# A change to a kernel

A Trainium2 kernel in Tile. Each change is traced through the code before it is run; then its result is given, and at the end why.

## The inputs

The reference program's inputs, by name, type and shape:

~~~text
x: float32 [4, 512, 512]
ctx_2048: float32 [4, 512, 512]
mask_BxS2_bk0: bool [4, 512]
L0_attn_q_w: float32 [512, 512]
L0_attn_q_b: float32 [512]
L0_attn_kv_w: float32 [1024, 512]
L0_attn_kv_b: float32 [1024]
L0_attn_o_w: float32 [512, 512]
L0_xattn_gamma: float32 []
L0_ffn_w_gate: float32 [2048, 512]
L0_ffn_w_up: float32 [2048, 512]
L0_ffn_w_down: float32 [512, 2048]
L1_attn_Wqkv: float32 [512, 1536]
L1_attn_bqkv: float32 [1536]
L1_attn_Wo: float32 [512, 512]
L1_attn_bo: float32 [512]
L1_ffn_gate_up_packed: int32 [2816, 64]
L1_ffn_gate_up_scales: float16 [4, 2816]
L1_ffn_down_packed: int32 [512, 176]
L1_ffn_down_scales: float16 [11, 512]
~~~

## The kernel

This version passes the check below.

~~~python
import math
from contextlib import ExitStack
import numpy as np
import concourse.bass as bass
import concourse.tile as tile
from concourse import mybir
from concourse.masks import make_identity
F32 = mybir.dt.float32
F32R = mybir.dt.float32r
F16 = mybir.dt.float16
BF16 = mybir.dt.bfloat16
I32 = mybir.dt.int32
U8 = mybir.dt.uint8
AF = mybir.ActivationFunctionType
ALU = mybir.AluOpType
AX = mybir.AxisListType
PSUM = bass.MemoryType.PSUM
B, S, D = 4, 512, 512
P = 128
NT = 4
MAGIC = 12582912.0
RSQRT_SEED = float(0x5F3759DF)
O_BUFS, T_BUFS, X_BUFS, W_BUFS, PA_BUFS, PB_BUFS = 74, 12, 8, 4, 4, 4
class Pipe:
    def __init__(self):
        self.todo = []
    def later(self, n, fn, *args):
        self.todo.append([n, fn, args])
    def tick(self):
        now, self.todo = self.todo, []
        keep = []
        for e in now:
            e[0] -= 1
            if e[0] > 0:
                keep.append(e)
            else:
                e[1](*e[2])
        self.todo = keep + self.todo
    def drain(self):
        while self.todo:
            self.tick()
            yield
class Net:
    def __init__(self, ctx, tc, args):
        self.tc = tc
        self.nc = tc.nc
        self.a = args
        self.n = 0
        pool = lambda name, **kw: ctx.enter_context(tc.tile_pool(name=name, **kw))
        self.const = pool("const", bufs=1)
        self.op = pool("op", bufs=O_BUFS)
        self.tp = pool("tp", bufs=T_BUFS)
        self.xp = pool("xp", bufs=X_BUFS)
        self.wp_ = pool("wp", bufs=W_BUFS)
        self.small = pool("small", bufs=4)
        self.psa = pool("psa", bufs=PA_BUFS, space=PSUM)
        self.psb = pool("psb", bufs=PB_BUFS, space=PSUM)
        nc = self.nc
        self.ident = self.c("ident", [P, P])
        make_identity(nc, self.ident)
        self.ident16 = self.c("ident16", [P, P], BF16)
        nc.vector.tensor_copy(self.ident16, self.ident)
        self.ones = self.c("ones", [P, P])
        nc.gpsimd.memset(self.ones, 1.0)
        scratch = lambda name, shape: nc.dram_tensor(name, shape, F32, kind="Internal").ap()
        self.had_scratch = scratch("had_scratch", (2, 2048, 512))
        self.xd = [args["x"]] + [scratch(f"x{i}", (B, S, D)) for i in range(1, 6)] + [args["out"]]
        self.bg = {}
        self.gu, self.dn = {}, []
        self.pre = {}
        self.w1 = {}
        self.tern = {name: {} for name in self.TERNARY}
    def uid(self, s):
        self.n += 1
        return f"{s}_{self.n}"
    def sb(self, pool, tag, name, dt, cols):
        return pool.tile([P, 2048 // mybir.dt.size(dt)], dt, tag=tag, name=self.uid(name))[:, :cols]
    def o(self, name, dt=F32, cols=512):
        return self.sb(self.op, "o", name, dt, cols)
    def t(self, name, dt=F32, cols=512):
        return self.sb(self.tp, "t", name, dt, cols)
    def x(self, name):
        return self.sb(self.xp, "x", name, F32, 512)
    def w(self, name, dt=F32):
        return self.sb(self.wp_, "w", name, dt, 512)
    def s(self, tag, cols, bufs=4):
        return self.small.tile([P, cols], F32, tag=tag, bufs=bufs, name=self.uid(tag))
    def c(self, name, shape, dt=F32):
        return self.const.tile(shape, dt, tag=name, name=name)
    def pa(self, name):
        return self.psa.tile([P, 512], F32, tag="a", name=self.uid(name))
    def pb(self, name, dt=F32):
        return self.psb.tile([P, 2048 // mybir.dt.size(dt)], dt, tag="b", name=self.uid(name))
    def split(self, src, name, lo_eng=None, hi_eng=None):
        nc = self.nc
        hi = self.o(name + "h", F32R)
        lo = self.o(name + "l", F32R)
        if hi_eng is None or hi_eng is nc.scalar:
            nc.scalar.copy(hi, src)
        else:
            hi_eng.tensor_copy(hi, src)
        (lo_eng or nc.vector).tensor_tensor(lo, src, hi.bitcast(F32), ALU.subtract)
        return hi, lo
    def mm3(self, out, pairs, start=True):
        nc = self.nc
        n = len(pairs)
        for i, ((lh, ll), (rh, rl)) in enumerate(pairs):
            nc.tensor.matmul(out, lh, rh, start=start and i == 0, stop=False)
            nc.tensor.matmul(out, lh, rl, start=False, stop=False)
            nc.tensor.matmul(out, ll, rh, start=False, stop=i == n - 1)
    @staticmethod
    def cols(pair, c):
        return pair[0][:, c], pair[1][:, c]
    def rsqrt(self, ve, s):
        nc = self.nc
        sh, y, t = s[:, 0:4], s[:, 4:8], s[:, 8:12]
        nc.vector.tensor_scalar(sh.bitcast(I32), ve.bitcast(I32), 1, None, ALU.logical_shift_right)
        nc.vector.tensor_scalar(y.bitcast(I32), sh.bitcast(I32), -1.0, RSQRT_SEED, ALU.mult, ALU.add)
        for _ in range(3):
            nc.gpsimd.tensor_tensor(t, y, y, ALU.mult)
            nc.gpsimd.tensor_tensor(t, t, ve, ALU.mult)
            nc.gpsimd.tensor_scalar(t, t, -0.5, 1.5, ALU.mult, ALU.add)
            nc.gpsimd.tensor_tensor(y, y, t, ALU.mult)
        return y
    def ln_stats(self, y, i, ln):
        nc = self.nc
        nc.vector.bn_stats(ln[:, 8:14], y)
        nc.vector.bn_aggr(ln[:, 2 * i : 2 * i + 2], ln[:, 8:14])
    def ln_tile(self):
        return self.s("ln", 32, 3)
    def ln_rsqrt(self, ln):
        nc = self.nc
        ve = ln[:, 16:20]
        nc.vector.tensor_scalar(ve, ln[:, 0:8].rearrange("p (i two) -> p i two", two=2)[:, :, 1], 1e-5, None, ALU.add)
        self.rsqrt(ve, ln[:, 20:32])
    def finish(self, pipe, ys, ln, phase, b):
        nc = self.nc
        self.ln_rsqrt(ln)
        def norm(i):
            nc.vector.tensor_scalar(ys[i], ys[i], ln[:, 2 * i : 2 * i + 1], ln[:, 24 + i : 25 + i], ALU.subtract, ALU.mult)
        def store(i):
            nc.sync.dma_start(self.xd[phase + 1][b, i * P : (i + 1) * P, :], ys[i])
        for i in range(NT):
            pipe.later(2, norm, i)
            pipe.later(3, store, i)
    def transpose4(self, srcs, j, name):
        pt = self.pb(name)
        for i in range(NT):
            self.nc.tensor.transpose(pt[:, i * P : (i + 1) * P], srcs[i][:, j * P : (j + 1) * P], self.ident)
        return pt
    def load(self, t, ap):
        self.nc.sync.dma_start(t, ap)
        return t
    def load_x(self, phase, b):
        return [self.load(self.x("x"), self.xd[phase][b, i * P : (i + 1) * P, :]) for i in range(NT)]
    def load_pairs(self, pipe, srcs, name, res, lag=3):
        fs = [self.load(self.o(name), ap) for ap in srcs]
        for n, f in enumerate(fs):
            pipe.later(lag + n // 2, lambda f=f: res.append(self.split(f, name, lo_eng=self.nc.gpsimd)))
    def feature_major(self, pipe, x, name, res):
        for k in range(NT):
            pipe.tick()
            pt = self.transpose4(x, k, name)
            pipe.later(1, lambda pt=pt: res.append(self.split(pt, name)))
            yield
    def l0_attn_weights(self):
        nc, a = self.nc, self.a
        self.qkb = self.c("qkb", [P, 12])
        nc.sync.dma_start(self.qkb, a["qkv_b"])
        rows = lambda n: [a[n][k * P : (k + 1) * P, :] for k in range(NT)]
        srcs = [("xT", [a["x_t"][0, k * P : (k + 1) * P, :] for k in range(NT)]), ("wq", rows("qw_t")), ("wk", rows("kw_t")), ("ow", rows("ow_t")), ("vw", rows("vw"))]
        fs = {}
        for n, name in [(k, m) for g in ((0, 1), (2,), (3, 4)) for k in range(NT) for m in g]:
            nm, src = srcs[name]
            fs[nm, n] = self.load(self.o(nm), src[n])
        self.rope_cos = self.load(self.o("rope_cos"), a["rope_cos"])
        self.rope_sin = self.load(self.o("rope_sin"), a["rope_sin"])
        nc.vector.tensor_scalar(self.qkb[:, 0:NT], self.qkb[:, 0:NT], P ** -0.5, None, ALU.mult)
        self.wp = {}
        for i, ((nm, k), f) in enumerate(fs.items()):
            self.wp[nm, k] = self.split(f, nm, lo_eng=nc.vector if i % 3 else nc.gpsimd)
        self.pre["xT", 0] = [self.wp["xT", k] for k in range(NT)]
        self.wqk = [[self.wp[nm, k] for k in range(NT)] for nm in ("wq", "wk")]
    def l0_attn_wvo(self, pipe):
        nc = self.nc
        self.wvo = []
        ow, vw = [[self.wp[nm, k] for k in range(NT)] for nm in ("ow", "vw")]
        for m in range(NT):
            pipe.tick()
            ps = self.pa("wvo")
            self.mm3(ps, [(self.cols(vw[k], slice(m * P, (m + 1) * P)), ow[k]) for k in range(NT)])
            pipe.later(1, lambda ps=ps: self.wvo.append(self.split(ps, "wvo")))
            yield
        ps = self.pb("bvo")
        for k in range(NT):
            bvb = self.t("bvb", cols=P)
            nc.vector.tensor_scalar(bvb, self.ones, self.qkb[:, 8 + k : 9 + k], None, ALU.mult)
            bp = self.t("bvp", F32R, 256)
            nc.vector.tensor_copy(bp[:, 0:P], bvb)
            nc.vector.tensor_tensor(bp[:, P:256], bvb, bp.bitcast(F32)[:, 0:P], ALU.subtract)
            for n, (l, r) in enumerate(((0, 0), (0, 1), (1, 0))):
                nc.tensor.matmul(ps, bp[:, l * P : l * P + P], ow[k][r], start=k == 0 and n == 0, stop=k == 3 and n == 2)
        self.bvo = self.o("bvo")
        nc.scalar.copy(self.bvo, ps)
        self.wp = {}
    def l0_attn(self, b):
        nc, a = self.nc, self.a
        pipe = Pipe()
        xT = self.pre.pop(("xT", b))
        qk = ([], [])
        def evac(ps, w, m):
            z = self.t("z")
            nc.scalar.activation(z, ps, AF.Identity, bias=self.qkb[:, w * NT + m : w * NT + m + 1], scale=1.0 if w else P ** -0.5)
            sw = self.t("sw")
            nc.sync.dma_start(sw[0:64, :], z[64:128, :])
            nc.sync.dma_start(sw[64:128, :], z[0:64, :])
            def turn():
                nc.vector.tensor_tensor(z, z, self.rope_cos, ALU.mult)
                nc.gpsimd.tensor_tensor(sw, sw, self.rope_sin, ALU.mult)
            def join():
                nc.vector.tensor_tensor(z, z, sw, ALU.add)
                qk[w].append(self.split(z, "qk"))
            pipe.later(2, turn)
            pipe.later(3, join)
        for w in range(2):
            for m in range(NT):
                pipe.tick()
                ps = self.pa("qk")
                self.mm3(ps, [(self.cols(self.wqk[w][k], slice(m * P, (m + 1) * P)), xT[k]) for k in range(NT)])
                pipe.later(1, evac, ps, w, m)
                yield
        if b == 0:
            yield from self.l0_attn_wvo(pipe)
        if b + 1 < B:
            self.load_pairs(pipe, [a["x_t"][b + 1, k * P : (k + 1) * P, :] for k in range(NT)], "xT", self.pre.setdefault(("xT", b + 1), []))
        v = []
        for i in range(NT):
            pipe.tick()
            ps = self.pa("v")
            self.mm3(ps, [(self.cols(xT[k], slice(i * P, (i + 1) * P)), self.wvo[k]) for k in range(NT)])
            pipe.later(1, lambda ps=ps: v.append(self.split(ps, "v")))
            yield
        x = self.load_x(0, b)
        yield from pipe.drain()
        yield "next"
        q, k = qk
        sm = self.s("asm", 12)
        es = []
        def soft(ps, i):
            nc.vector.tensor_reduce(sm[:, i : i + 1], ps, AX.X, ALU.max, negate=True)
            e = self.o("ae")
            nc.scalar.activation(e, ps, AF.Exp, bias=sm[:, i : i + 1], accum_out=sm[:, 4 + i : 5 + i])
            es.append(e)
        for i in range(NT):
            pipe.tick()
            ps = self.pa("as")
            self.mm3(ps, [(self.cols(q[m], slice(i * P, (i + 1) * P)), k[m]) for m in range(NT)])
            nc.gpsimd.tensor_tensor(x[i], x[i], self.bvo, ALU.add)
            pipe.later(1, soft, ps, i)
            yield
        yield from pipe.drain()
        nc.vector.reciprocal(sm[:, 8:12], sm[:, 4:8])
        pT = []
        yield from self.feature_major(pipe, es, "ap", pT)
        yield from pipe.drain()
        yield from self.value_rows(pipe, pT, v, x, sm[:, 8:12], 0, b)
    def value_rows(self, pipe, pT, v, x, r, phase, b):
        nc = self.nc
        ln = self.ln_tile()
        def add(ps, i):
            nc.vector.scalar_tensor_tensor(x[i], ps, r[:, i : i + 1], x[i], ALU.mult, ALU.add)
            self.ln_stats(x[i], i, ln)
        for i in range(NT):
            pipe.tick()
            ps = self.pa("pv")
            self.mm3(ps, [(self.cols(pT[j], slice(i * P, (i + 1) * P)), v[j]) for j in range(NT)])
            pipe.later(1, add, ps, i)
            yield
        yield from pipe.drain()
        self.finish(pipe, x, ln, phase, b)
        yield from pipe.drain()
    def l0_xattn_ctx(self, b):
        nc, a = self.nc, self.a
        kd, kl = [], []
        for n in range(NT):
            fs = []
            for h in range(2):
                r = a["ctx"][b, n * P + h * 64 : n * P + h * 64 + 64, :]
                f = self.o("kf")
                nc.sync.dma_start(f[0:64, :], r)
                nc.sync.dma_start(f[64:128, :], r)
                fs.append(f)
            yield
            yield
            lo = self.o("kl", F32R)
            for h in range(2):
                hi = self.o("kd", F32R)
                nc.scalar.copy(hi, fs[h])
                q = slice(h * 64, h * 64 + 64)
                nc.gpsimd.tensor_tensor(lo[q, :], fs[h][q, :], hi.bitcast(F32)[q, :], ALU.subtract)
                kd.append(hi)
            kl.append(lo)
            yield
        cT = [self.load(self.o("cT"), a["ctx_t"][b, k * P : (k + 1) * P, :]) for k in range(NT)]
        self.pre["ctx", b] = kd, kl, cT
    def l0_xattn(self, b):
        nc = self.nc
        pipe = Pipe()
        x = self.load_x(1, b)
        yield from self.bg["B", b]
        kd, kl, cT = self.pre.pop(("ctx", b))
        ln = self.ln_tile()
        us = {}
        def stacks(n):
            u = [self.o("qu", F32R), self.o("qv", F32R)]
            for h in range(2):
                q, o = slice(h * 64, h * 64 + 64), slice(64 - h * 64, 128 - h * 64)
                nc.scalar.activation(u[h][q, :], x[n][q, :], AF.Copy, scale=0.125)
                nc.vector.scalar_tensor_tensor(u[h][o, :], x[n][q, :], 0.125, u[h].bitcast(F32)[q, :], ALU.mult, ALU.subtract)
            us[n] = u
        def soft(ps, sm, h, i, es):
            nc.vector.tensor_reduce(sm[:, h : h + 1], ps, AX.X, ALU.max, negate=True)
            e = self.o("be")
            nc.scalar.activation(e, ps, AF.Exp, bias=sm[:, h : h + 1], accum_out=sm[:, 2 + h : 3 + h])
            es[h].append(e)
        def norm(sm, es, i):
            nc.vector.reciprocal(sm[:, 4:6], sm[:, 2:4])
            for h in range(2):
                nc.gpsimd.tensor_scalar(es[h][i], es[h][i], sm[:, 4 + h : 5 + h], 1.0, ALU.mult, ALU.mult)
        def turn(n, es, j, po):
            pTs = []
            for h in range(2):
                pt = self.transpose4(es[h], j, "bT")
                pT = self.t("bpT")
                (nc.scalar.copy if h == 0 else nc.vector.tensor_copy)(pT, pt)
                pTs.append(pT)
            pipe.later(1, out, n, j, po, pTs)
        def out(n, j, po, pTs):
            if j == 0:
                po.append(self.pb("bo"))
            for h in range(2):
                c = n * P + h * 64
                nc.tensor.matmul(po[0][h * 64 : h * 64 + 64, :], cT[j][:, c : c + 64], pTs[h], start=j == 0, stop=j == NT - 1)
            if j == NT - 1:
                pipe.later(1, add, n, po[0])
        def add(n, ps):
            nc.vector.scalar_tensor_tensor(x[n], ps, self.gamma, x[n], ALU.mult, ALU.add)
            self.ln_stats(x[n], n, ln)
        stacks(0)
        yield
        for n in range(NT):
            u, es, po = us.pop(n), [[], []], []
            for i in range(NT):
                pipe.tick()
                if (n, i) == (0, 2) and b + 1 < B:
                    self.bg["B", b + 1] = self.l0_xattn_ctx(b + 1)
                if b + 1 < B and ("B", b + 1) in self.bg:
                    next(self.bg["B", b + 1], None)
                if i == 2 and n + 1 < NT:
                    stacks(n + 1)
                sm = self.s("bsm", 6, 8)
                for h in range(2):
                    ps = self.pa("bs")
                    c = slice(i * P, (i + 1) * P)
                    q = slice(h * 64, h * 64 + 64)
                    nc.tensor.matmul(ps, u[h][:, c], kd[2 * n + h], start=True, stop=False)
                    nc.tensor.matmul(ps, u[h][q, c], kl[n][q, :], start=False, stop=True)
                    pipe.later(1, soft, ps, sm, h, i, es)
                pipe.later(2, norm, sm, es, i)
                pipe.later(6, turn, n, es, i, po)
                yield
        yield "next"
        yield from pipe.drain()
        self.finish(pipe, x, ln, 1, b)
        yield from pipe.drain()
    TERNARY = ("wg_t", "wu_t", "wd_t")
    def ternary_chunks(self, name):
        w = self.a[name]
        return [(k, c, w[k * P : (k + 1) * P, c * 512 : (c + 1) * 512]) for c in range(w.shape[1] // 512) for k in range(w.shape[0] // P)]
    def l0_ffn_scales(self):
        nc = self.nc
        self.had = self.c("had", [P, P], F32R)
        self.had16 = self.load(self.c("had16", [P, P]), self.a["had16"])
        f = self.w("had")
        nc.sync.dma_start(f[:, 0:P], self.a["had"])
        nc.vector.tensor_copy(self.had, f[:, 0:P])
        self.mean, self.scale = {}, {}
        pipe = Pipe()
        for name in self.TERNARY:
            chunks = self.ternary_chunks(name)
            part = self.c(name + "_abs", [P, len(chunks)])
            def absum(f, n):
                nc.vector.tensor_reduce(part[:, n : n + 1], f, AX.X, ALU.add, apply_absolute_value=True)
            for n, (k, c, ap) in enumerate(chunks):
                pipe.tick()
                pipe.later(2, absum, self.load(self.w("tw"), ap), n)
                yield
            yield from pipe.drain()
            m = self.c(name + "_mean", [P, 4])
            nc.vector.tensor_reduce(m[:, 2:3], part, AX.X, ALU.add)
            yield
            ps = self.pb("tot")
            nc.tensor.matmul(ps[:, 0:1], self.ones, m[:, 2:3], start=True, stop=True)
            yield
            nc.vector.tensor_scalar(m[:, 0:1], ps[:, 0:1], 1.0 / (len(chunks) * P * 512), 1e-5, ALU.mult, ALU.max)
            nc.vector.reciprocal(m[:, 1:2], m[:, 0:1])
            self.mean[name], self.scale[name] = m[:, 0:1], m[:, 1:2]
    def l0_ffn_weights(self):
        nc = self.nc
        pipe = Pipe()
        order = [("wg_t", x) for x in self.ternary_chunks("wg_t")]
        up = [("wu_t", x) for x in self.ternary_chunks("wu_t")]
        order = [e for c in range(4) for e in order[4 * c : 4 * c + 4] + up[4 * c : 4 * c + 4]]
        order += [("wd_t", x) for x in self.ternary_chunks("wd_t")]
        cur = []
        def quant(name, k, c, f):
            nc.gpsimd.tensor_scalar(f, f, self.scale[name], MAGIC, ALU.mult, ALU.add)
            nc.gpsimd.tensor_scalar(f, f, MAGIC + 1.0, MAGIC - 1.0, ALU.min, ALU.max)
            pipe.later(1, put, name, k, c, f)
        def put(name, k, c, f):
            if not cur:
                cur.append(self.o("tb", BF16, 1024))
            o = cur[0][:, 0:512] if len(cur) == 1 else cur[0][:, 512:1024]
            cur.append(o)
            nc.scalar.activation(o, f, AF.Copy, bias=-MAGIC)
            self.tern[name][k, c] = o
            if len(cur) == 3:
                cur.clear()
        for name, (k, c, ap) in order:
            pipe.tick()
            pipe.later(2, quant, name, k, c, self.load(self.w("tw"), ap))
            yield
        yield from pipe.drain()
    def l0_ffn(self, b):
        nc = self.nc
        pipe = Pipe()
        x = self.load_x(2, b)
        yield
        yield
        cm = self.s("cm", 40, 2)
        am, a1, sc, cs, f2 = (cm[:, 4 * n : 4 * n + 4] for n in range(5))
        for i in range(NT):
            nc.vector.tensor_reduce(am[:, i : i + 1], x[i], AX.X, ALU.max, apply_absolute_value=True)
        yield
        nc.vector.tensor_scalar(a1, am, 1e-5, 1.0 / 128.0, ALU.max, ALU.mult)
        nc.vector.reciprocal(sc, a1)
        qs = []
        for i in range(NT):
            f = self.t("qf")
            nc.vector.tensor_scalar(f, x[i], sc[:, i : i + 1], MAGIC, ALU.mult, ALU.add)
            q = self.t("q", BF16, 512)
            nc.vector.tensor_scalar(q, f, MAGIC, 127.0, ALU.subtract, ALU.min)
            qs.append(q)
            if i % 2:
                yield
        qT = []
        for k in range(0, NT, 2):
            pt = self.pb("qT", BF16)
            for kk in range(2):
                for i in range(NT):
                    nc.tensor.transpose(pt[:, kk * 512 + i * P : kk * 512 + (i + 1) * P], qs[i][:, (k + kk) * P : (k + kk + 1) * P], self.ident16)
            q = self.o("qT", BF16, 1024)
            nc.scalar.copy(q, pt)
            qT += [q[:, 0:512], q[:, 512:1024]]
            yield
        ps = self.pb("arow")
        dgs = []
        for i in range(NT):
            dg = self.t("dg", cols=P)
            nc.gpsimd.tensor_scalar(dg, self.ident, a1[:, i : i + 1], 0.0, ALU.mult, ALU.add)
            nc.tensor.matmul(ps[:, i * P : (i + 1) * P], self.ones, dg, start=True, stop=True)
        arow = self.o("arow")
        nc.scalar.activation(arow, ps, AF.Copy, scale=self.mean["wg_t"])
        nc.vector.tensor_scalar(cs, a1, self.mean["wu_t"], 1.0 / math.sqrt(2048.0), ALU.mult, ALU.mult)
        yield
        scratch = self.had_scratch[b % 2]
        def gate(o, pg, pu):
            g = self.t("g")
            nc.vector.tensor_tensor(g, pg, arow, ALU.mult)
            nc.scalar.activation(g, g, AF.Silu)
            pipe.later(1, up, o, pu, g)
        def up(o, pu, g):
            nc.vector.tensor_tensor(g, pu, g, ALU.mult)
            hi, lo = self.t("hh", F32R), self.t("hl", F32R)
            nc.scalar.copy(hi, g)
            nc.gpsimd.tensor_tensor(lo, g, hi.bitcast(F32), ALU.subtract)
            pipe.later(2, had, o, hi, lo)
        def had(o, hi, lo):
            ph = self.pb("ph")
            nc.tensor.matmul(ph, self.had, hi, start=True, stop=False)
            nc.tensor.matmul(ph, self.had, lo, start=False, stop=True)
            pipe.later(1, keep, o, ph)
        def keep(o, ph):
            w = self.t("hw")
            nc.scalar.copy(w, ph)
            pipe.later(1, lambda: nc.sync.dma_start(scratch[o * P : (o + 1) * P, :], w))
        tern = self.tern
        for o in range(16):
            pipe.tick()
            c, m = o // 4, slice((o % 4) * P, (o % 4) * P + P)
            self.need("C", lambda: (3, c) in tern["wu_t"])
            pg, pu = self.pa("pg"), self.pa("pu")
            for k in range(NT):
                nc.tensor.matmul(pg, tern["wg_t"][k, c][:, m], qT[k], start=k == 0, stop=k == NT - 1)
            for k in range(NT):
                nc.tensor.matmul(pu, tern["wu_t"][k, c][:, m], qT[k], start=k == 0, stop=k == NT - 1)
            pipe.later(1, gate, o, pg, pu)
            yield "next" if o == 8 else None
        yield from pipe.drain()
        z = [self.load(self.o("z"), scratch.rearrange("(i c b) t -> c i b t", i=16, c=16)[c]) for c in range(16)]
        ln = self.ln_tile()
        yield
        yield
        q2T = {}
        def amax(am, i, g, ps, fs):
            nc.vector.tensor_reduce(am[:, g : g + 1], ps, AX.X, ALU.max, apply_absolute_value=True)
            f = self.o("q2f")
            nc.scalar.copy(f, ps)
            fs.append(f)
        def scales(am, i, fs):
            a2, s2 = am[:, 4:5], am[:, 5:6]
            nc.vector.tensor_reduce(a2, am[:, 0:4], AX.X, ALU.max)
            nc.vector.tensor_scalar(a2, a2, cs[:, i : i + 1], None, ALU.mult)
            nc.vector.tensor_scalar(a2, a2, 1e-5, 1.0 / 128.0, ALU.max, ALU.mult)
            nc.vector.reciprocal(s2, a2)
            nc.vector.tensor_scalar(s2, s2, cs[:, i : i + 1], None, ALU.mult)
            nc.vector.tensor_scalar(f2[:, i : i + 1], a2, self.mean["wd_t"], None, ALU.mult)
            for half in range(2):
                pipe.later(1 + half, quant, i, half, fs, s2)
        def quant(i, half, fs, s2):
            q = self.t("q2", BF16, 1024)
            for g in range(2):
                f = fs[half * 2 + g]
                nc.vector.tensor_scalar(f, f, s2, MAGIC, ALU.mult, ALU.add)
                nc.vector.tensor_scalar(q[:, g * 512 : g * 512 + 512], f, MAGIC, 127.0, ALU.subtract, ALU.min)
            pipe.later(1, turn, i, half, q)
        def turn(i, half, q):
            pt = self.pb("q2T", BF16)
            for c in range(8):
                nc.tensor.transpose(pt[:, c * P : (c + 1) * P], q[:, c * P : (c + 1) * P], self.ident16)
            pipe.later(1, flip, i, half, pt)
        def flip(i, half, pt):
            q = self.o("q2T", BF16, 1024)
            nc.scalar.copy(q, pt)
            q2T[i, half] = q
            if half:
                pipe.later(1, down, i)
        def down(i):
            ps = self.pb("dn")
            for c in range(16):
                nc.tensor.matmul(ps, q2T[i, c // 8][:, (c % 8) * P : (c % 8) * P + P], tern["wd_t"][c, 0], start=c == 0, stop=c == 15)
            pipe.later(1, add, i, ps)
        def add(i, ps):
            nc.vector.scalar_tensor_tensor(x[i], ps, f2[:, i : i + 1], x[i], ALU.mult, ALU.add)
            self.ln_stats(x[i], i, ln)
        self.need("C", lambda: (15, 0) in tern["wd_t"])
        for i in range(NT):
            am2, fs = self.s("am2", 6), []
            for g in range(4):
                pipe.tick()
                ps = self.pb("had2")
                for c in range(4):
                    nc.tensor.matmul(ps[:, c * P : (c + 1) * P], z[g * 4 + c][:, i * P : (i + 1) * P], self.had16, start=True, stop=True)
                pipe.later(1, amax, am2, i, g, ps, fs)
                yield
            pipe.later(2, scales, am2, i, fs)
        yield from pipe.drain()
        self.finish(pipe, x, ln, 2, b)
        yield from pipe.drain()
    def l1_attn_weights(self):
        nc, a = self.nc, self.a
        b1 = self.load(self.c("b1", [P, 16]), a["bqkv"])
        nc.vector.tensor_scalar(b1[:, 12:16], b1[:, 0:NT], 32.0 ** -0.5, None, ALU.mult)
        self.b1 = b1
        self.thr = self.load(self.c("thr", [P, 8]), a["thr"])
        self.m10k = self.c("m10k", [P, 1])
        nc.gpsimd.memset(self.m10k, -10000.0)
        self.negm = self.c("negm", [P, P], BF16)
        nc.gpsimd.memset(self.negm, -1e30)
        nc.gpsimd.affine_select(self.negm, self.negm, pattern=[[1, P]], compare_op=ALU.is_gt, fill=0.0, base=0, channel_multiplier=-1)
        f = self.w("after")
        nc.gpsimd.memset(f[:, 0:P], 1.0)
        nc.gpsimd.affine_select(f[:, 0:P], f[:, 0:P], pattern=[[-1, P]], compare_op=ALU.is_gt, fill=0.0, base=0, channel_multiplier=1)
        self.after = self.c("after", [P, P], F32R)
        nc.vector.tensor_copy(self.after, f[:, 0:P])
        self.onesr = self.c("onesr", [P, P], F32R)
        nc.vector.tensor_copy(self.onesr, self.ones)
        pipe = Pipe()
        order = [(c, k, a["wqkv"][k * P : (k + 1) * P, c * 512 : (c + 1) * 512]) for c in (0, 1, 2) for k in range(NT)]
        order += [(3, k, a["wo"][k * P : (k + 1) * P, :]) for k in range(NT)]
        def put(c, k, f):
            self.w1[k, c] = self.split(f, "w1", lo_eng=nc.gpsimd)
        for c, k, ap in order:
            pipe.tick()
            pipe.later(2, put, c, k, self.load(self.w("w1"), ap))
            yield
        yield from pipe.drain()
        ps = self.pb("bo1")
        for k in range(NT):
            bvb = self.t("bvb", cols=P)
            nc.vector.tensor_scalar(bvb, self.ones, b1[:, 8 + k : 9 + k], None, ALU.mult)
            bp = self.t("bvp", F32R, 256)
            nc.vector.tensor_copy(bp[:, 0:P], bvb)
            nc.vector.tensor_tensor(bp[:, P:256], bvb, bp.bitcast(F32)[:, 0:P], ALU.subtract)
            for n, (l, r) in enumerate(((0, 0), (0, 1), (1, 0))):
                nc.tensor.matmul(ps, bp[:, l * P : l * P + P], self.w1[k, 3][r], start=k == 0 and n == 0, stop=k == 3 and n == 2)
        self.bo1 = self.load(self.o("bo1"), a["bo"].to_broadcast([P, 512]))
        yield
        yield
        nc.vector.tensor_tensor(self.bo1, ps, self.bo1, ALU.add)
        self.w1["done"] = True
    def l1_attn(self, b):
        nc = self.nc
        pipe = Pipe()
        x = self.load_x(3, b)
        yield
        yield
        yield
        xT = []
        yield from self.feature_major(pipe, x, "dx", xT)
        self.need("D", lambda: (3, 2) in self.w1)
        st = {}
        def project(w, m):
            ps = self.pa("dq")
            self.mm3(ps, [(self.cols(self.w1[k, w], slice(m * P, (m + 1) * P)), xT[k]) for k in range(NT)])
            pipe.later(1, pair, w, m, ps)
        def pair(w, m, ps):
            f = self.t("dqf")
            if w == 0:
                nc.scalar.activation(f, ps, AF.Identity, bias=self.b1[:, 12 + m : 13 + m], scale=32.0 ** -0.5)
            else:
                nc.scalar.activation(f, ps, AF.Identity, bias=self.b1[:, NT + m : NT + m + 1])
            hi, lo = self.t("dqh", F32R), self.t("dql", F32R)
            nc.vector.tensor_copy(hi, f)
            nc.vector.tensor_tensor(lo, f, hi.bitcast(F32), ALU.subtract)
            pipe.later(1, stack, w, m, hi, lo)
        def stack(w, m, hi, lo):
            for h in range(4):
                k3 = self.o("stk")
                for r, src in enumerate((hi, lo, hi) if w == 0 else (hi, hi, lo)):
                    nc.sync.dma_start(k3[r * 32 : r * 32 + 32, :], src[h * 32 : h * 32 + 32, :].bitcast(F32))
                st[w, m * 4 + h] = k3[0:96, :].bitcast(F32R)
        v, vp = [], []
        def values(ps):
            f, hi, lo = self.o("dv"), self.o("dvh", F32R), self.o("dvl", F32R)
            nc.scalar.copy(f, ps)
            nc.vector.tensor_copy(hi, f)
            nc.gpsimd.tensor_tensor(lo, f, hi.bitcast(F32), ALU.subtract)
            v.append(f)
            vp.append((hi, lo))
        yield from pipe.drain()
        for w in range(2):
            pipe.tick()
            project(w, 0)
            yield
        for i in range(NT):
            pipe.tick()
            ps = self.pa("dv")
            self.mm3(ps, [(self.cols(xT[k], slice(i * P, (i + 1) * P)), self.w1[k, 2]) for k in range(NT)])
            pipe.later(1, values, ps)
            yield
        self.need("D", lambda: "done" in self.w1)
        dm = self.s("dm", 256, 2)
        nm, den, em, rd = (dm[:, 64 * n : 64 * n + 64] for n in range(4))
        oT, cur, suf, half = [], [], {}, []
        def later_sum(i):
            ps = self.pb("suf")
            todo = [(self.after, vp[i][0]), (self.after, vp[i][1])]
            for j in range(i + 1, NT):
                todo += [(self.onesr, vp[j][0]), (self.onesr, vp[j][1])]
            for n, (l, r) in enumerate(todo):
                nc.tensor.matmul(ps, l, r, start=n == 0, stop=n == len(todo) - 1)
            pipe.later(1, keep_sum, i, ps)
        def keep_sum(i, ps):
            suf[i] = self.o("suf")
            nc.scalar.copy(suf[i], ps)
        def scores(hh):
            q3, k3 = st.pop((0, hh)), st.pop((1, hh))
            p01, p2, p3 = self.pa("ds"), self.pa("ds"), self.pa("ds")
            tiles = []
            for i, (ps, o) in enumerate(((p01, 0), (p01, 256), (p2, 0), (p3, 0))):
                w = max(256, P * (i + 1))
                nc.tensor.matmul(ps[:, o : o + w], q3[:, i * P : (i + 1) * P], k3[:, 0:w], start=True, stop=False)
                w = o + P * (i + 1)
                nc.tensor.matmul(ps[:, w - P : w], self.ident16, self.negm, start=False, stop=True)
                tiles.append(ps[:, o:w])
            pipe.later(1, soft, hh, tiles)
        def soft(hh, tiles):
            n4 = nm[:, hh * 4 : hh * 4 + 4]
            for i, ps in enumerate(tiles):
                nc.vector.tensor_reduce(n4[:, i : i + 1], ps, AX.X, ALU.max, negate=True)
            nc.vector.tensor_tensor(n4, n4, self.thr[:, 0:4], ALU.min)
            e02, e1, e3 = self.t("de"), self.t("de"), self.t("de")
            es = [e02[:, 0:P], e1[:, 0 : 2 * P], e02[:, P:512], e3]
            for i, ps in enumerate(tiles):
                nc.scalar.activation(es[i], ps, AF.Exp, bias=n4[:, i : i + 1], accum_out=den[:, hh * 4 + i : hh * 4 + i + 1])
            pipe.later(1, turn, hh, es)
        def turn(hh, es):
            for n, js in enumerate(((0,), (1, 3), (2,))):
                pt, o = half.pop() if n == 2 and hh % 2 else (self.pb("dT"), 0)
                at = []
                for j in js:
                    for i in range(j, NT):
                        nc.tensor.transpose(pt[:, o + (i - j) * P : o + (i - j + 1) * P], es[i][:, j * P : (j + 1) * P], self.ident)
                    at.append((hh, j, o))
                    o += (NT - j) * P
                if o < 512:
                    half.append((pt, o))
                    continue
                if n == 2:
                    at.append((hh - 1, 2, 0))
                f = self.o("dpT")
                (nc.vector.tensor_copy if n == 1 else nc.scalar.copy)(f, pt)
                for hj, j, o in at:
                    cur.append((j, hj, f[:, o : o + (NT - j) * P]))
            if hh % 4 == 3:
                pipe.later(1, values_out)
        def values_out():
            po = self.pb("do")
            for j, hj, p in sorted(cur, key=lambda c: c[:2]):
                h = hj % 4
                nc.tensor.matmul(po[h * 32 : h * 32 + 32, j * P :], v[j][:, hj * 32 : hj * 32 + 32], p, start=j == 0, stop=j == NT - 1)
            cur.clear()
            pipe.later(1, keep_out, po)
        def keep_out(po):
            f = self.o("doT")
            nc.scalar.copy(f, po)
            oT.append(f)
        for hh in range(16):
            pipe.tick()
            if hh % 4 < 2 and hh < 12:
                project(hh % 4, hh // 4 + 1)
            if hh < 4:
                later_sum(hh)
            scores(hh)
            yield
        yield "next"
        yield from pipe.drain()
        by_tile = lambda t: t.rearrange("p (h i) -> p i h", i=4)
        nc.scalar.activation(em, nm, AF.Exp, bias=self.m10k)
        cnt = self.thr[:, 4:8].unsqueeze(2).to_broadcast([P, 4, 16])
        nc.vector.tensor_tensor(by_tile(rd), by_tile(em), cnt, ALU.mult)
        nc.vector.tensor_tensor(rd, den, rd, ALU.add)
        nc.vector.reciprocal(rd, rd)
        os = []
        hv = lambda t: t.rearrange("p (h d) -> p h d", h=16)
        wide = lambda t, i: by_tile(t)[:, i, :].unsqueeze(2).to_broadcast([P, 16, 32])
        def merge(i, pt):
            o = self.o("do")
            nc.vector.tensor_tensor(o, pt, suf[i], ALU.add)
            nc.gpsimd.tensor_tensor(hv(o), hv(o), wide(rd, i), ALU.mult)
            os.append(o)
        for i in range(NT):
            pipe.tick()
            nc.gpsimd.tensor_tensor(hv(suf[i]), hv(suf[i]), wide(em, i), ALU.mult)
            nc.gpsimd.tensor_tensor(x[i], x[i], self.bo1, ALU.add)
            pipe.later(1, merge, i, self.transpose4(oT, i, "dto"))
            yield
        yield from pipe.drain()
        oF = []
        yield from self.feature_major(pipe, os, "dF", oF)
        yield from pipe.drain()
        ln = self.ln_tile()
        def add(ps, i):
            nc.vector.tensor_tensor(x[i], ps, x[i], ALU.add)
            self.ln_stats(x[i], i, ln)
        for i in range(NT):
            pipe.tick()
            ps = self.pa("dy")
            self.mm3(ps, [(self.cols(oF[k], slice(i * P, (i + 1) * P)), self.w1[k, 3]) for k in range(NT)])
            pipe.later(1, add, ps, i)
            yield
        yield from pipe.drain()
        self.finish(pipe, x, ln, 3, b)
        yield from pipe.drain()
    def l1_xattn_weights(self):
        nc = self.nc
        self.row0 = self.c("row0", [P, P], BF16)
        nc.gpsimd.memset(self.row0, 0.0)
        nc.gpsimd.memset(self.row0[0:1, :], 1.0)
    def l1_xattn(self, b):
        nc, a = self.nc, self.a
        pipe = Pipe()
        x = self.load_x(4, b)
        mk = self.t("mk", U8, 512)
        nc.sync.dma_start(mk, a["mask"][b : b + 1, :].to_broadcast([P, 512]))
        cT, cn, xT = [], [], []
        rows = lambda n: [a[n][b, k * P : (k + 1) * P, :] for k in range(NT)]
        self.load_pairs(pipe, rows("ctx_t"), "ecT", cT)
        yield
        em = self.s("em", 20, 2)
        valid = em[:, 16:17]
        pipe.tick()
        yield
        pen = self.t("pen", BF16, 512)
        nc.vector.tensor_scalar(pen, mk, 1.0, 1e30, ALU.subtract, ALU.mult)
        nc.vector.tensor_reduce(valid, mk, AX.X, ALU.max)
        yield from self.feature_major(pipe, x, "ex", xT)
        yield from pipe.drain()
        self.load_pairs(pipe, rows("ctx"), "ecn", cn)
        es = []
        scale = 512.0 ** -0.5
        def soft(ps, i):
            nc.vector.tensor_reduce(em[:, i : i + 1], ps, AX.X, ALU.max, negate=True)
            nc.vector.tensor_scalar(em[:, i : i + 1], em[:, i : i + 1], scale, None, ALU.mult)
            e = self.o("ee")
            nc.scalar.activation(e, ps, AF.Exp, bias=em[:, i : i + 1], scale=scale, accum_out=em[:, 4 + i : 5 + i])
            es.append(e)
        for i in range(NT):
            pipe.tick()
            ps = self.pa("es")
            nc.tensor.matmul(ps, self.row0, pen, start=True, stop=False)
            self.mm3(ps, [(self.cols(xT[k], slice(i * P, (i + 1) * P)), cT[k]) for k in range(NT)], start=False)
            pipe.later(1, soft, ps, i)
            yield
        yield "next"
        yield from pipe.drain()
        nc.vector.reciprocal(em[:, 8:12], em[:, 4:8])
        nc.vector.tensor_scalar(em[:, 8:12], em[:, 8:12], valid, None, ALU.mult)
        pT = []
        yield from self.feature_major(pipe, es, "ep", pT)
        yield from pipe.drain()
        yield from self.value_rows(pipe, pT, cn, x, em[:, 8:12], 4, b)
    def fp4_pair(self, packed, scales):
        nc = self.nc
        w, sc, f = self.w("p4", I32), self.w("p4s", F16), self.w("p4f")
        nc.sync.dma_start(w, packed)
        nc.sync.dma_start(sc, scales.to_broadcast([P, 512]))
        nc.vector.tensor_scalar(w, w, self.sh4, self.c6, ALU.logical_shift_left, ALU.arith_shift_right)
        nc.vector.tensor_scalar(w, w, self.msk4, None, ALU.bitwise_and)
        nc.vector.scalar_tensor_tensor(f, w.bitcast(F32), 2.0 ** 126, sc, ALU.mult, ALU.mult)
        return self.split(f, "p4", lo_eng=nc.gpsimd)
    def l1_ffn_weights(self):
        nc, a = self.nc, self.a
        i4 = self.c("i4", [P, 3], I32)
        nc.sync.dma_start(i4, a["i4"])
        self.sh4, self.msk4, self.c6 = i4[:, 0:1], i4[:, 1:2], i4[:, 2:3]
        yield
        for i in range(11):
            for u in range(2):
                self.gu[i, u] = self.fp4_pair(a["gu_p"][i, u], a["gu_s"][i, u : u + 1, :])
                yield
            self.dn.append(self.fp4_pair(a["dn_p"][i], a["dn_s"][i : i + 1, :]))
            yield
    def l1_ffn(self, b):
        nc = self.nc
        pipe = Pipe()
        x = self.load_x(5, b)
        yield
        yield
        xT = []
        yield from self.feature_major(pipe, x, "fx", xT)
        yield from pipe.drain()
        acc = []
        def gate(i, pg, pu):
            g = self.t("fg")
            nc.scalar.activation(g, pg, AF.Silu)
            nc.vector.tensor_tensor(g, pu, g, ALU.mult)
            hi, lo = self.t("fhh", F32R), self.t("fhl", F32R)
            nc.scalar.copy(hi, g)
            nc.vector.tensor_tensor(lo, g, hi.bitcast(F32), ALU.subtract)
            pipe.later(1, down, i, (hi, lo))
        def down(i, h):
            if i == 0:
                acc.extend(self.pb("facc") for _ in range(NT))
            for t in range(NT):
                c = slice(t * P, (t + 1) * P)
                for n, (l, r) in enumerate(((0, 0), (0, 1), (1, 0))):
                    nc.tensor.matmul(acc[t], h[l][:, c], self.dn[i][r], start=i == 0 and n == 0, stop=i == 10 and n == 2)
        for i in range(11):
            self.need("F", lambda: len(self.dn) > min(10, i + 1))
            pipe.tick()
            pp = []
            for u in range(2):
                ps = self.pa("fg")
                self.mm3(ps, [(self.cols(self.gu[i, u], slice(k * P, (k + 1) * P)), xT[k]) for k in range(NT)])
                pp.append(ps)
            pipe.later(1, gate, i, *pp)
            yield
        yield "next"
        x = self.load_x(5, b)
        yield from pipe.drain()
        fm = self.s("fm", 24, 2)
        ss, ve = fm[:, 0:4], fm[:, 4:8]
        ys = []
        for i in range(NT):
            y = self.t("fy")
            nc.scalar.copy(y, acc[i])
            sq = self.t("fsq")
            nc.scalar.activation(sq, y, AF.Square, accum_out=ss[:, i : i + 1])
            ys.append(y)
            yield
        nc.vector.tensor_scalar(ve, ss, 1.0 / 512.0, 1e-6, ALU.mult, ALU.add)
        r = self.rsqrt(ve, fm[:, 8:20])
        yield
        yield
        ln = self.ln_tile()
        for i in range(NT):
            nc.vector.scalar_tensor_tensor(ys[i], ys[i], r[:, i : i + 1], x[i], ALU.mult, ALU.add)
            self.ln_stats(ys[i], i, ln)
            yield
        self.finish(pipe, ys, ln, 5, b)
        yield from pipe.drain()
    def need(self, key, ready):
        while not ready():
            if next(self.bg[key], "end") == "end":
                assert ready(), key
def lanes(tasks, step):
    tasks, live = list(tasks), []
    n, may = 0, True
    while tasks or live:
        if tasks and len(live) < 2 and (may or not live):
            live.append(tasks.pop(0)())
            n, may = n + 1, False
        for g in list(live):
            said = next(g, "end")
            if said == "end":
                live.remove(g)
            elif said == "next":
                may = True
        step(n)
def body(tc, args, phases=range(6)):
    with ExitStack() as ctx:
        net = Net(ctx, tc, args)
        net.gamma = net.load(net.c("gamma", [P, 1]), args["gamma"].to_broadcast([P, 1]))
        if 0 in phases:
            net.l0_attn_weights()
        net.l1_xattn_weights()
        net.bg = {("B", 0): net.l0_xattn_ctx(0), "C0": net.l0_ffn_scales(), "C": net.l0_ffn_weights(), "D": net.l1_attn_weights(), "F": net.l1_ffn_weights()}
        f = [net.l0_attn, net.l0_xattn, net.l0_ffn, net.l1_attn, net.l1_xattn, net.l1_ffn]
        beside = [(1, 4, "C0"), (4, 4, ("B", 0)), (7, 8, "C"), (12, 12, "D"), (20, 20, "F")]
        def step(n):
            if len(phases) == 6:
                for first, last, key in beside:
                    if first <= n <= last:
                        next(net.bg[key], None)
        def start(p, b):
            if b == 0 and p == 2:
                for _ in net.bg["C0"]:
                    pass
            return f[p](b)
        lanes([(lambda p=p, b=b: start(p, b)) for p in phases for b in range(B)], step)
def body_phase(tc, args, phase):
    global Net
    base = Net
    class One(base):
        def __init__(self, *a):
            super().__init__(*a)
            self.xd[phase] = args["x"]
            self.xd[phase + 1] = args["out"]
    Net = One
    try:
        body(tc, args, [phase])
    finally:
        Net = base
def layout(inp):
    f = {k: np.asarray(v) for k, v in inp.items()}
    d = {}
    half = 64
    inv = (np.float32(1.0) / np.float32(10000.0) ** (np.arange(half, dtype=np.float32) / np.float32(half))).astype(np.float32)
    fr = np.arange(S, dtype=np.float32)[:, None] * inv[None, :]
    cos, sin = np.cos(fr).astype(np.float32).T, np.sin(fr).astype(np.float32).T
    c2, s2 = np.concatenate([cos, cos], 0), np.concatenate([-sin, sin], 0)
    d["rope_cos"], d["rope_sin"] = c2, s2
    d["x"] = f["x"]
    d["x_t"] = f["x"].transpose(0, 2, 1)
    d["qw_t"] = f["L0_attn_q_w"].T
    d["kw_t"] = f["L0_attn_kv_w"][:512].T
    d["vw"] = f["L0_attn_kv_w"][512:]
    d["ow_t"] = f["L0_attn_o_w"].T
    d["qkv_b"] = np.concatenate([f["L0_attn_q_b"].reshape(4, P).T, f["L0_attn_kv_b"].reshape(8, P).T], 1)
    d["gamma"] = f["L0_xattn_gamma"].reshape(1, 1)
    d["ctx"] = f["ctx_2048"]
    d["ctx_t"] = f["ctx_2048"].transpose(0, 2, 1)
    d["wg_t"] = f["L0_ffn_w_gate"].T
    d["wu_t"] = f["L0_ffn_w_up"].T
    d["wd_t"] = f["L0_ffn_w_down"].T.reshape(16, 16, 8, 512).transpose(1, 0, 2, 3).reshape(2048, 512)
    h2 = np.array([[1, 1], [1, -1]], np.float32)
    h16 = np.kron(np.kron(h2, h2), np.kron(h2, h2))
    d["had"] = np.kron(h16, np.kron(h2, np.kron(h2, h2)))
    d["had16"] = np.kron(h16, np.eye(8, dtype=np.float32))
    d["wqkv"] = f["L1_attn_Wqkv"]
    d["bqkv"] = np.concatenate([f["L1_attn_bqkv"].reshape(12, P).T, np.zeros((P, 4), np.float32)], 1)
    d["wo"] = f["L1_attn_Wo"]
    d["bo"] = f["L1_attn_bo"].reshape(1, 512)
    t = np.arange(512)
    thr = np.where(t < 511, 10000.0, 3e38).astype(np.float32).reshape(4, P).T
    d["thr"] = np.concatenate([thr, (511 - t).astype(np.float32).reshape(4, P).T], 1)
    d["mask"] = f["mask_BxS2_bk0"]
    d["gu_p"] = np.repeat(f["L1_ffn_gate_up_packed"].T, 8, 0).reshape(4, P, 2, 11, P).transpose(3, 2, 1, 0, 4).reshape(11, 2, P, 512)
    d["dn_p"] = np.repeat(f["L1_ffn_down_packed"].T, 8, 0).reshape(11, P, 512)
    d["gu_s"] = f["L1_ffn_gate_up_scales"].reshape(4, 2, 11, P).transpose(2, 1, 0, 3).reshape(11, 2, 512)
    d["dn_s"] = f["L1_ffn_down_scales"]
    i4 = np.zeros((P, 3), np.int32)
    i4[:, 0] = 28 - 4 * (np.arange(P) % 8)
    i4[:, 1] = np.uint32(0x81C00000).view(np.int32)
    i4[:, 2] = 6
    d["i4"] = i4
    return {k: np.ascontiguousarray(v) for k, v in d.items()}
def kernel(**inputs):
    import concourse.bacc as _bacc
    from concourse.bass_utils import run_bass_kernel_spmd as _run
    nc = _bacc.Bacc("TRN2", target_bir_lowering=False, num_devices=1)
    arrays = layout(inputs)
    args = {k: nc.dram_tensor(f"in_{k}", v.shape, mybir.dt.from_np(v.dtype), kind="ExternalInput").ap() for k, v in arrays.items()}
    args["out"] = nc.dram_tensor("out_0_dram", (B, S, D), F32, kind="ExternalOutput").ap()
    with tile.TileContext(nc) as tc:
        body(tc, args)
    r = _run(nc, [{f"in_{k}": v for k, v in arrays.items()}], core_ids=[0])
    return r.results[0]["out_0_dram"]
~~~

## The check

Each version is built for the chip and then run in the instruction-level simulator with its race detector on. The run must end, and the outputs must be finite and agree with the reference within bounds. A version can fail by a data race, a semaphore race, a deadlock, NaN or inf, wrong values, a read of memory that it has not written, or a refusal by the build. The simulator fills memory that was never written with NaN and refuses most reads of bytes that still belong to an earlier tile. Tile gives a tile its slot at its first write; tiles of one tag take their slots in the order in which the code first writes them, while other ready work may be reordered; a deadlock over slots is found when the kernel is built.

## Change 1, to the kernel above

~~~diff
--- before.py
+++ after.py
@@ -21,6 +21,8 @@
 MAGIC = 12582912.0
 RSQRT_SEED = float(0x5F3759DF)
 O_BUFS, T_BUFS, X_BUFS, W_BUFS, PA_BUFS, PB_BUFS = 74, 12, 8, 4, 4, 4
+ORDER = "A0 A1 B0 A2 B1 A3 B2 C0 B3 C1 C2 C3 D0 D1 D2 D3 E0 E1 E2 E3 F0 F1 F2 F3"
+BESIDE = [("A1","B2","C0"),("A0","A1",("B",0)),("A3","B2","C"),("C3", "C3", "D"), ("E3", "E3", "F")]
 class Pipe:
     def __init__(self):
         self.todo = []
@@ -928,18 +930,18 @@
         net.l1_xattn_weights()
         net.bg = {("B", 0): net.l0_xattn_ctx(0), "C0": net.l0_ffn_scales(), "C": net.l0_ffn_weights(), "D": net.l1_attn_weights(), "F": net.l1_ffn_weights()}
         f = [net.l0_attn, net.l0_xattn, net.l0_ffn, net.l1_attn, net.l1_xattn, net.l1_ffn]
-        beside = [(1, 4, "C0"), (4, 4, ("B", 0)), (7, 8, "C"), (12, 12, "D"), (20, 20, "F")]
+        order = ORDER.split() if len(phases) == 6 else ["ABCDEF"[p] + str(b) for p in phases for b in range(B)]
         def step(n):
             if len(phases) == 6:
-                for first, last, key in beside:
-                    if first <= n <= last:
+                for first, last, key in BESIDE:
+                    if order.index(first) < n <= order.index(last) + 1:
                         next(net.bg[key], None)
-        def start(p, b):
-            if b == 0 and p == 2:
+        def start(name):
+            if name == "C0":
                 for _ in net.bg["C0"]:
                     pass
-            return f[p](b)
-        lanes([(lambda p=p, b=b: start(p, b)) for p in phases for b in range(B)], step)
+            return f["ABCDEF".index(name[0])](int(name[1]))
+        lanes([lambda name=name: start(name) for name in order], step)
 def body_phase(tc, args, phase):
     global Net
     base = Net
~~~

### Trace

**1. The diff, hunk by hunk.**
- Hunk 1 adds two constants. `ORDER` is a task list that mixes layers A, B and C. `BESIDE` replaces the numeric windows with named ones.
- Hunk 2 drops `beside` and builds `order`. The gate becomes `order.index(first) < n <= order.index(last) + 1`.
- It also makes `start` take a name, and `lanes` take tasks from `order`.
- No shape, bank, semaphore or tag is edited. What moves is program order, and with it the lifetimes in tags "o" (74 slots), "t" (12), "x" (8), "w" (4), "a" (4) and "b" (4).

**2. The windows in numbers.** The indices are A0=0, A1=1, A3=5, B2=6, C3=11, E3=19.
- "C0": 1 < n <= 7, so n = 2..7 (was 1..4).
- ("B",0): 0 < n <= 2, so n = 1..2 (was 4).
- "C": n = 6..7 (was 7..8).
- "D": n = 12 and "F": n = 20, both as before.

The large move is `l0_xattn_ctx(0)`, which now starts beside A0 instead of beside A3.

**3. Are the weight scales ready when `quant` reads `self.scale[name]`?** Each ternary matrix has 16 chunks. `l0_ffn_scales` yields 16 + 2 (drain) + 2 = 20 times per name, so about 60 steps in all.
- A0 yields 8 + 4 + 4 + 1 = 17 times and says "next" on iteration 18, so A1 starts on iteration 19.
- A0's tail yields 4+1+4+1+4+1+3 = 18 times and ends on iteration 37. So n = 2 lasts 19 iterations.
- n = 3 adds about 18, n = 4 about 14 and n = 5 about 18, near 69 before n = 6.

The scales exist before "C" begins, so no missing key follows. `start("C0")` also exhausts the generator.

**4. Do the DRAM and data dependences hold in the new order?** B(b) reads `self.xd[1][b]`, which `store` of A(b) writes. B0 comes third, and starts only when a lane is free, after A0 has ended. B1 follows A1, B2 follows A2, B3 follows A3, and C(b) follows B(b). `self.pre["xT", b+1]` is filled in A(b) before its "next", and `self.bg["B", b+1]` is created inside B(b). Each read has its writer earlier in the code.

**5. Does the earlier `l0_xattn_ctx(0)` fit in tag "o"?** Start from `l0_attn_weights`. It loads 20 raw tiles, 2 rope tiles and 40 split tiles: 62, below 74. After the splits the 20 raw tiles die. Live: wqk 16, ow/vw 16, xT(0) 8, rope 2 = 42.

The context generator advances once at the end of each iteration with n = 1. It takes 2 `kf` on steps 1, 4, 7, 10, then one `kl` and two `kd` on steps 3, 6, 9, 12. On step 13 it loads four `cT`. So by iteration 13 it holds 8 + 4 + 4 = 16 tiles that stay until B0.

**6. A0, iterations 5 to 12.** `evac` runs one tick after the projection and `join` three ticks later, so `qk` pairs arrive on iterations 5..12, two tiles each. `wvo` pairs arrive on 10..13. On the tick of iteration 12: 42 + 16 + 6 + context 9 + `kf` 2 = 75, one over. Does that stop the build? The fourth `wvo` product can still run in another "a" slot and needs no new "o" tile. It ends the eight `vw` tiles, and the bias matmuls then end the eight `ow` tiles. This excess drains by reordering.

**7. A0, iterations 13 to 16.** Live after iteration 13: wqk 16, rope 2, xT(0) 8, qk 16, wvo 8, bvo 1, prefetch raw tiles 4, context 16 = 71. Iteration 14 adds a `v` pair: 73. Iteration 15 begins the xT(1) splits with `hi` 74 and `lo` 75. Again something can be freed: the four `v` products fill the four "a" slots without any new "o" tile, and the last of them ends xT(0), returning 8. The build gets past this too.

**8. Iteration 17, the last `v` split.** The drain runs `v.append(self.split(ps, "v"))` for i = 3. All raw tiles, xT(0), ow and vw are gone. Live once `hi` is written:
- wqk 16, read again by A1, A2, A3
- rope 2, read again by A1's `turn`
- wvo 8 and bvo 1, read again by later tasks
- qk of A0: 16
- v of A0: 7
- xT(1): 8
- context of B0: 16

The sum is 16+2+8+1+16+7+8+16 = 74. Every slot is taken, and `lo` is tile 75.

**9. Can any of the 74 be released without that `lo`?**
- qk dies only after all four "as" products, because each i reads every `q[m]` and `k[m]`.
- Tag "a" has 4 slots. The v3 bank is held, since the `lo` subtraction still has to read it. The next writers in code order are as0, then A1's first "qk" (A1 joins on iteration 19), then as1.
- An "as" bank is released by `soft`, which writes `e = self.o("ae")`. That tile comes after `lo` in "o" order, so it is blocked too. With v3, as0, A1's first projection and as1 in place, as2 waits on an evacuation. A1's bank can be emptied through tag "t", but even if it is, as0, as1, as2 and v3 fill all four and as3 never gets a bank.
- So qk is not freed. `v` needs the value rows, which need `es`.
- xT(1) needs A1's `v` products, whose banks come after as3.
- wqk, rope, wvo and bvo last until A3; the context lasts until B0.

Nothing frees a slot: `lo` waits on as3 and as3 waits on `lo`.

**10. The passing order, for comparison.** There the context starts at n = 4, so this point of A0 has 75 - 16 = 59 tiles. When A3 runs there is no further xT prefetch, and wqk, wvo and rope end in its first half. The moved window makes the difference.

**11. Remaining places.** Later, A1's tail beside B0's first half carries 27 weight tiles plus xT(2) 8, `v` 8, pT 8 and context 16 = 67, before `u` and `be` tiles. That is also crowded, but it comes after the stop. No new instruction or operand appears, so engine rules are unchanged.

**12. Weighing.** Data order and scales hold. The slot cycle in tag "o" follows from code order alone, with 75 tiles for 74 slots and no releasable holder, so it is not a matter of schedule. The build is expected to find a deadlock over slots at A0's last `v` split.

Verdict before the run: it deadlocks (chance of passing: 4 in 100).

### Result

The version deadlocked.

~~~text
DeadlockException: Deadlock detected!
Tile vl_176_680 (needed by I-682, InstTensorTensor from kernel.py::104) is waiting for a slot of tag 'o' of pool 'op' (bufs=74); all of that tag's slots are held by bvo_142_569, cT_150_596, cT_151_598, cT_152_600, cT_153_602, kd_111_447, kd_112_450, kd_131_530, kd_132_533, kd_73_276, kd_74_279, kd_91_359, kd_92_362, kl_110_446, kl_130_529, kl_72_275, kl_90_358, qkh_100_397, qkh_105_422, qkh_113_454, qkh_120_484, qkh_125_508, qkh_80_309, qkh_85_334, qkh_93_366, qkl_101_398, qkl_106_423, qkl_114_455, qkl_121_485, qkl_126_509, qkl_81_310, qkl_86_335, qkl_94_367, rope_cos_21_132, rope_sin_22_134,  [cut]
Tile qk_192_779 (needed by I-780, InstMatmult from kernel.py::110) is waiting for a slot of tag 'a' of pool 'psa' (bufs=4); all of that tag's slots are held by as_178_684, as_183_723, as_189_760, v_170_658.
Tile tw_833_3407 (needed by I-3408, InstDMACopy from kernel.py::154) is waiting for a slot of tag 'w' of pool 'wp' (bufs=4); all of that tag's slots are held by tw_797_3241, tw_805_3277, tw_814_3319, tw_823_3361.
If the tiles on a line above must be live at the same time, raise bufs= for their tag or give some of them another tag.
  line 1009, in kernel: with tile.TileContext(nc) as tc:
~~~

## Trying a fix

Steps 8 and 9 found it: vl_176_680 is the v split's lo, tag o's 74 slots include the kd, kl and cT context, and tag a holds as_178, as_183, as_189 and v_170. Context must miss A heads, B(b+1)'s included: A2's head would repeat the 75.

~~~diff
--- before.py
+++ after.py
@@ -23,5 +23,5 @@
 O_BUFS, T_BUFS, X_BUFS, W_BUFS, PA_BUFS, PB_BUFS = 74, 12, 8, 4, 4, 4
 ORDER = "A0 A1 B0 A2 B1 A3 B2 C0 B3 C1 C2 C3 D0 D1 D2 D3 E0 E1 E2 E3 F0 F1 F2 F3"
-BESIDE = [("A1","B2","C0"),("A0","A1",("B",0)),("A3","B2","C"),("C3", "C3", "D"), ("E3", "E3", "F")]
+BESIDE = [("A1","B2","C0"),("B0","B0",("B",0)),("A3","B2","C"),("C3", "C3", "D"), ("E3", "E3", "F")]
 class Pipe:
     def __init__(self):
@@ -357,5 +357,5 @@
                 if (n, i) == (0, 2) and b + 1 < B:
                     self.bg["B", b + 1] = self.l0_xattn_ctx(b + 1)
-                if b + 1 < B and ("B", b + 1) in self.bg:
+                if b + 2 == B and ("B", b + 1) in self.bg:
                     next(self.bg["B", b + 1], None)
                 if i == 2 and n + 1 < NT:
~~~

A0, A1 and A2 reach their last v split with 59 tiles of tag o instead of 75. Contexts 0, 1 and 2 then grow beside an A tail, whose demand falls to 51 before 16 context tiles and u join, about 71 at most. Only B2 still prefetches, with no A head after it. The hidden risk is C0's 24 ternary and 16 z tiles beside B3, counted near 67, and tags t and b in that new pairing. Chance of passing: 80 in 100.

The patched version deadlocked.

~~~text
DeadlockException: Deadlock detected!
Tile x_2543_10160 (needed by I-10161, InstDMACopy from kernel.py::154) is waiting for a slot of tag 'x' of pool 'xp' (bufs=8); all of that tag's slots are held by x_1933_7697, x_1934_7699, x_1935_7701, x_1936_7703, x_2087_8282, x_2088_8284, x_2089_8286, x_2090_8288.
Tile de_2276_8949 (needed by I-8953, InstActivation from kernel.py::698) is waiting for a slot of tag 't' of pool 'tp' (bufs=12); all of that tag's slots are held by de_2232_8783, de_2233_8784, de_2234_8785, de_2255_8875, de_2256_8876, de_2257_8877, de_2274_8947, de_2275_8948, dqh_2229_8772, dqh_2252_8864, dql_2230_8773, dql_2253_8865.
Tile dq_2292_9007 (needed by I-9008, InstMatmult from kernel.py::110) is waiting for a slot of tag 'a' of pool 'psa' (bufs=4); all of that tag's slots are held by ds_2261_8889, ds_2278_8957, ds_2279_8958, ds_2280_8959.
[cut]
~~~

### A second try, on top of the first

The first fault is gone; another that it hid shows in layer D. x_2543 is likely D1's load, while likely C3 holds x_1933 to x_1936 and D0 x_2087 to x_2090. Held de, dqh and dql tiles feed turn and stack, which write tag o; that line is cut, so a full o is likely. With B3 inside ORDER's C run, C1 starts near C0's iteration 47 and not 18. The pairing flips, and D0 starts when C3 is near iteration 18, before its z loads at 31; formerly near 44. Then w1 and bo1 33, wd 8 and z 16 make 57, beside C3's q2f and q2T and D0's xT, v, stk and dpT. The last C task must say "next" only after its z products; delaying that one signal keeps ORDER.

~~~diff
--- before.py
+++ after.py
@@ -508,5 +508,5 @@
                 nc.tensor.matmul(pu, tern["wu_t"][k, c][:, m], qT[k], start=k == 0, stop=k == NT - 1)
             pipe.later(1, gate, o, pg, pu)
-            yield "next" if o == 8 else None
+            yield "next" if o == 8 and b + 1 < B else None
         yield from pipe.drain()
         z = [self.load(self.o("z"), scratch.rearrange("(i c b) t -> c i b t", i=16, c=16)[c]) for c in range(16)]
@@ -567,4 +567,6 @@
                 yield
             pipe.later(2, scales, am2, i, fs)
+        if b + 1 == B:
+            yield "next"
         yield from pipe.drain()
         self.finish(pipe, x, ln, 2, b)
~~~

D0 now starts near iteration 50 of C3, when z is dead, so its xT, v and stk tiles meet only C3's q2f, q2T and wd remainder, as in the passing order. The D window lasts longer but its generator simply ends. In C3's z phase 57 tiles plus about 8 for q2f and q2T stay below 74. The risk is that margin, and any deadlock in the cut lines that came from an earlier C pairing. Chance of passing: 80 in 100.

The patched version passed the check.

The last run confirms that the patched version builds and passes; it was not run on a chip. The patch cures both slot deadlocks. It gives up context 0 ahead of B0, beside A0's and A1's heads (it now grows inside B0, beside A1's tail), the early prefetch of contexts 1 and 2, and part of D0's overlap with C3. The first try is too strict in "Context must miss A heads": A3's head prefetches no xT and ends wqk, so it stays well below 74 with a context beside it, as in the kernel before the change. By that count the prefetch of context 2 in B1 need not have been given up; this was not run. The 59 of that try is also short for A1, whose last v split meets 16 tiles of A0's `v` and `pT`, 75 in code order; A0's last "pv" product needs no new "o" tile and can end them. That a full tag "o" stopped layer D was guessed from a cut line. No hunk was tested alone, and `b + 2 == B` was chosen for this `ORDER`.

## Why change 1 failed

The rule is the check's: tiles of one tag get their slots in the order of their first writes, so a tile that waits also stops every later tile of its tag, even one whose writing would lead to a release. Before the change the context began at n = 4, beside A3's head, which prefetches no xT, and every A started before B0.

The second stop likely has the same form. The amount that two lanes hold depends on how far the older task has gone when the younger starts, and `lanes` sets that by the "next" of one task and the end of another. With every B before C0, D0 met C3 late by the iteration count; B3 after C0 moved that meeting earlier. The last run fits this reading, since only C3's signal was moved between the two tries, but no message printed the "o" line that would prove it.

On a chip. The build stops while the instructions are being ordered, so no program exists and nothing reaches a chip.

The trace in hindsight. The forecast was right. Steps 8 and 9 decided it. The projection that waits for a bank is by name order A1's third, ahead of as3; both A1 projections before it had been emptied, as step 9 allowed for the first, the only one it names.

Step 7 is false in "the four `v` products fill the four "a" slots": the v0 pair was already counted in iteration 14, so v0's bank is free and three products remain. Its conclusion stands, since the build reached the last v split; that also settles step 6's excess of one.

Step 11 looked past the stop, but only at A1's tail beside B0. Step 2 gives the "D" window rightly as n = 12 before and after, yet the same number no longer meant the same stage of C2 and C3. The fault in layer D was not foreseen. The patched version keeps `ORDER` and passes, so the mixed list itself fits in 74 slots.

To carry over. When a background generator is moved to start beside an earlier task, add the tiles it keeps to the peak of what that task and the one in the other lane hold in the shared tag. At the first tile over the limit, check whether any holder can be released without that tile, following the PSUM banks too. When tasks are reordered over two lanes, recount how far each later pair has gone when it meets.
